# A change to a kernel

A Trainium2 kernel in raw Bass. Each change is traced through the code before it is run; then its result is given, and at the end why.

## The inputs

The reference program's inputs, by name, type and shape:

~~~text
x: float32 [32, 64, 128]
ctx_1024: float32 [32, 64, 128]
mask_BxS2_bf1: bool [32, 64]
L0_xattn_sa_wq: float32 [128, 1024]
L0_xattn_sa_bq: float32 [1024]
L0_xattn_sa_wk: float32 [128, 1024]
L0_xattn_sa_bk: float32 [1024]
L0_xattn_sa_wv: float32 [128, 1024]
L0_xattn_sa_bv: float32 [1024]
L0_xattn_sa_wo: float32 [1024, 128]
L0_xattn_sa_bo: float32 [128]
L0_xattn_ca_wq: float32 [128, 1024]
L0_xattn_ca_bq: float32 [1024]
L0_xattn_ca_wk: float32 [128, 1024]
L0_xattn_ca_bk: float32 [1024]
L0_xattn_ca_wv: float32 [128, 1024]
L0_xattn_ca_bv: float32 [1024]
L0_xattn_ca_wo: float32 [1024, 128]
L0_xattn_ca_bo: float32 [128]
L0_xattn_ffn_w1: float32 [128, 512]
L0_xattn_ffn_b1: float32 [512]
L0_xattn_ffn_w2: float32 [512, 128]
L0_xattn_ffn_b2: float32 [128]
L0_xattn_ln1_g: float32 [128]
L0_xattn_ln1_b: float32 [128]
L0_xattn_ln2_g: float32 [128]
L0_xattn_ln2_b: float32 [128]
L0_xattn_ln3_g: float32 [128]
L0_xattn_ln3_b: float32 [128]
L1_xattn_Wq: float32 [128, 1024]
L1_xattn_Wk: float32 [128, 1024]
L1_xattn_Wv: float32 [128, 1024]
L1_xattn_Wo: float32 [1024, 128]
L1_xattn_ln_gamma: float32 [128]
L1_xattn_ln_beta: float32 [128]
~~~

## The kernel

This version passes the check below. Parts that the changes do not touch are left out, as marked.

~~~python
from contextlib import ExitStack
import numpy as np
import concourse.bass as bass
from concourse import mybir
ALU = mybir.AluOpType
ACT = mybir.ActivationFunctionType
F32 = mybir.dt.float32
F32R = mybir.dt.float32r
BF16 = mybir.dt.bfloat16
AX_X = mybir.AxisListType.X
B, S, E = 32, 64, 128
H, D = 16, 64
PAIRS = H // 2
UNITS = B // 2
CU = 2
CT = CU * 128
LAYERS = 3
N = LAYERS * UNITS
# ... lines 19 to 23 left out
FIRST, END = -2, N + 2
# ... lines 25 to 27 left out
def ffn_chunk(u):
    g = (u - 5) // 2
    return g if u % 2 and UNITS // 2 <= g < UNITS else None
# ... lines 31 to 36 left out
def rotary(u):
    return projected(u) is not None and projected(u) * 2 // UNITS == 2
def split_heads(u):
    return 2 * UNITS <= u < N
# ... lines 41 to 46 left out
def split_in(u):
    g = projected(u + 1)
    return g if u % 2 and g is not None and g * CU < 2 * UNITS else None
def by_head(u):
    return attends(u) and rotary(u)
def defers(u):
    return by_head(u) and u > 2 * UNITS - 1
def turned_by(u):
    return "AA" if by_head(u) or u >= N - 2 else "DD"
def rest_by_scalar(u):
    return by_head(u) and by_head(u + 1)
def gain_step(f):
# ... lines 59 to 64 stand in the diff
    values = [("V", j, "A") for j in range(2)] if attends(u) else []
    probabilities = [("P", j, turned_by(u)[j]) for j in range(2)] if turns(u) and not defers(u) else []
    deferred = [("PP", j, "A") for j in range(2)] if defers(u - 1) else []
    result = [("Y", 0, "D")] if finishes(u) else []
    project = []
# ... lines 70 to 80 stand in the diff
            + result + next_in
    if u == N - 2:
        return deferred + values + heads + probabilities + result
    if u % 2:
        return heads + values + probabilities + project + result
    return deferred + heads + turn_in + values + probabilities + project[:3] + result + project[3:]
class Tally:
    def __init__(self, events):
        self.events = {u: [tuple(e) for e in events(u)] for u in range(FIRST, END)}
    def before(self, u):
        return sum(len(self.events[v]) for v in range(FIRST, u))
    def at(self, u, *event):
        return self.before(u) + self.events[u].index(event) + 1
FILL = Tally(lambda u: [(n, j) for n, j, _ in fills(u)])
EMPTY_A = Tally(lambda u: [(n, j) for n, j, who in fills(u) if "A" in who])
EMPTY_D = Tally(lambda u: [(n, j) for n, j, who in fills(u) if "D" in who])
ALL_FILLS = [(u, n, j, who) for u in range(FIRST, END) for n, j, who in fills(u)]
# ... lines 98 to 124 left out
PSTEP = Tally(lambda u: residual_steps(u)
              + ([("fres",)] if ffn_chunk(u) is not None else [])
              + ([(n, 0) for n in (LN_STEPS[:2] if by_vector(u) else LN_STEPS + ["out"])] if finishes(u) else [])
              + ([("feps",), ("frstd",)] if ffn_chunk(u) is not None else []))
def rotations(name, j):
    return (0, 1) if (name, j) == ("Kr", 3) else (1,)
ROTATED = Tally(lambda u: [(n, j, v) for n, j, _ in fills(u) if n[1:] == "r" for v in rotations(n, j)])
def stat_step(u):
    return N - 1 if u == N - 2 else u
def vector_order(u):
    emptied = [("empty", at) for at, (_, _, who) in enumerate(fills(u)) if "D" in who]
    if not attends(u):
        weights = [("weights", 0), ("weights", 1)]
        return weights + emptied if u == FIRST else emptied + weights[1:] if u < 0 else emptied
    before = [("norm", j, u - 1) for j in range(1 if rest_by_scalar(u - 1) else 2)] if by_head(u - 1) else []
    maxima = [("max", 0)] + ([] if split_heads(u) else [("max", 1)])
    fgain = [("fgain", 0)] if gained(u) is not None else []
    fout = [("fout", 0)] if ffn_chunk(u - 2) is not None else []
    names = [fills(u)[at][0] for _, at in emptied]
    def those(*wanted):
        return [e for e, n in zip(emptied, names) if n in wanted]
    weights, more_weights = [("weights", 0)], [("weights", 1)]
    ffn = those("F2")
# ... lines 148 to 155 stand in the diff
        late = [("empty", len(fills(N - 2)) - 1, N - 2)]
        return maxima + [("shift", 0), ("shift", 1)] + late + [("norm", 0, u - 1), ("norm", 1, u - 1), ("sum", 0),
# ... lines 158 to 166 stand in the diff
    emptied = [(at, n, j) for at, (n, j, who) in enumerate(fills(u)) if "A" in who]
    first = ("PP",) if attends(u) and u >= N - 2 else ("PP", "O", "FT", "V")
    ahead = [e for e in emptied if e[1] in first or e[1] == "T" and u % 2 == 0]
    return ahead, [e for e in emptied if e not in ahead]
def build(nc, a, out):
    ctx = ExitStack()
    with ctx:
        def sb(name, shape, dt=F32):
            return ctx.enter_context(nc.sbuf_tensor(name, shape, dt))
        def psum(name):
            return ctx.enter_context(nc.psum_tensor(name, [128, 512], F32))
        def sem(name):
            return ctx.enter_context(nc.semaphore(name))
        X = sb("X", [128, UNITS, E])
        raw = sb("raw", [128, UNITS // CU, CU, 2 * S])
        xT_hi = sb("xT_hi", [128, 2, CU, 3 * S], F32R)
        xT_lo = sb("xT_lo", [128, 2, CU, 3 * S], F32R)
        cT_hi = sb("cT_hi", [128, UNITS // CU, CU, 3 * S], F32R)
        cT_lo = sb("cT_lo", [128, UNITS // CU, CU, 3 * S], F32R)
        w_raw = [sb(f"w{n}_raw", [128, H * D]) for n in "qkv"]
        w_hi = [sb(f"w{n}_hi", [128, H * D], F32R) for n in "qkv"]
        w_lo = [sb(f"w{n}_lo", [128, H * D], F32R) for n in "qkv"]
        wo = sb("wo", [128, 2, PAIRS, E])
# ... lines 190 to 193 left out
        bq, bk, bv = (columns[:, 2 * PAIRS * n:2 * PAIRS * n + 2 * PAIRS].rearrange("d (l p) -> d l p", l=2) for n in range(3))
# ... lines 195 to 197 left out
        bvwo = sb("bvwo", [128, 2, E])
# ... lines 199 to 204 left out
        valid = sb("valid", [128, LAYERS, UNITS])
# ... lines 206 to 218 left out
        z = sb("z", [128, 2, E])
        zn = sb("zn", [128, E])
        stat = sb("stat", [128, 6])
# ... lines 222 to 225 left out
        y_out = sb("y_out", [128, 2, E])
        x2 = sb("x2", [128, 4, E])
# ... lines 228 to 231 left out
        fres = sb("fres", [128, 2, E])
        fz = sb("fz", [128, 2, E])
        fstat = sb("fstat", [128, 2, 6])
        fmv = sb("fmv", [128, 2, 2])
        frstd = sb("frstd", [128, 2])
        ps_a = ctx.enter_context(nc.psum_tensor("ps_a", [128, 4, 512], F32))
        ps_p = [psum(f"ps_p{j}") for j in range(BANKS)]
        raw_loaded = [sem(f"raw{k}_loaded") for k in range(3)]
# ... lines 240 to 246 stand in the diff
        mask_loaded = sem("mask_loaded")
        w_loaded = [sem(f"w{n}_loaded") for n in "qkv"]
        wo_loaded = sem("wo_loaded")
        first_loaded = sem("first_loaded")
        w1_loaded = sem("w1_loaded")
        w_hi_ready = [sem(f"w{n}_hi_ready") for n in "qkv"]
        w_ready = [sem(f"w{n}_ready") for n in "qkv"]
        setup_pool = sem("setup_pool")
        setup_dve = sem("setup_dve")
        multiplied = sem("multiplied")
        bvwo_done = sem("bvwo_done")
        bvwo_read = sem("bvwo_read")
        filled = sem("filled")
        act_emptied = sem("act_emptied")
        dve_emptied = sem("dve_emptied")
        scored = sem("scored")
        shifted = sem("shifted")
        exped = sem("exped")
        normed = sem("normed")
        normed_rest = sem("normed_rest")
        weighted = sem("weighted")
        headed = sem("headed")
        dve_step = sem("dve_step")
        pool_step = sem("pool_step")
        repeated = sem("repeated")
        rotated = sem("rotated")
        stored = [sem(f"stored{v}") for v in range(2)]
        block = ctx.enter_context(nc.Block())
        prefix = ["L0_xattn_sa_", "L0_xattn_ca_", "L1_xattn_"]
        def weight(layer, which):
            return a[prefix[layer] + (("w" if layer < 2 else "W") + which)]
        def rows(ap):
            return ap.partition_broadcast(128)
# ... lines 280 to 290 stand in the diff
            return {(UNITS - 3, False): (1, 0), (UNITS - 2, False): (1, 1),
                    (2 * UNITS - 3, False): (2, 0), (2 * UNITS - 3, True): (2, 1), (2 * UNITS - 1, True): (2, 2)}\
                .get((u, after_input))
        def inputs_of(g):
            layer, place = g * CU // UNITS, g % (UNITS // CU)
            x = (xT_hi[:, g % 2, :, :], xT_lo[:, g % 2, :, :])
            return x, (cT_hi[:, place, :, :], cT_lo[:, place, :, :]) if layer else x
        def by_unit(columns):
            return columns.rearrange("e (u t) -> e u t", u=CU)
# ... lines 300 to 302 left out
        def products(layer):
            return turn[:, layer, :, :].rearrange("d a (p e) -> d (a p) e", e=E)
        def ring(u, at):
            return ps_p[(FILL.before(u) + at) % BANKS]
        def head_bank(u, b):
            return ring(u, head_at(u) + b) if heads_in_ring(u) else ps_a[:, 2 + b, :]
        def head_at(u):
            return [n for n, _, _ in fills(u)].index("O")
        @block.sync
        def _(sp):
            tokens = a["x"].rearrange("(u b) s e -> (b s) u e", b=2)
# ... lines 314 to 322 stand in the diff
            sp.dma_start(w_raw[2][:, :], weight(0, "v")).then_inc(w_loaded[2], 16)
            sp.dma_start(raw[:, 1, :, :], turned_x[:, 1, :, :]).then_inc(raw_loaded[1], 16)
            for layer in range(2):
                sp.dma_start(wo[:, layer, :, :], weight(layer, "o").rearrange("(p r) e -> r p e", r=128))\
                  .then_inc(wo_loaded, 16)
            sp.dma_start(raw[:, 2:UNITS // CU, :, :], turned_x[:, 2:UNITS // CU, :, :]).then_inc(raw_loaded[2], 16)
            sp.dma_start(across[:, :, :], rows(a["across"])).then_inc(const_loaded, 16)
            sp.dma_start(X[:, :, :], tokens).then_inc(x_loaded, 16)
            sp.dma_start(rope[:, :, :, :], a["rope"]).then_inc(const_loaded, 16)
            sp.dma_start(w1_raw, a["L0_xattn_ffn_w1"]).then_inc(w1_loaded, 16)
            sp.dma_start(w2[:, :, :], a["L0_xattn_ffn_w2"].rearrange("(c r) e -> r c e", r=128)).then_inc(w2_loaded, 16)
            result = out.rearrange("(u b) s e -> (b s) u e", b=2)
            for u in range(1, END + 1):
                if u in (1, UNITS + 1):
                    layer = u // UNITS
                    for n in range(3):
                        sp.wait_ge(w_ready[n], parts_ready(layer, n))
                        sp.dma_start(w_raw[n][:, :], weight(layer + 1, "qkv"[n])).then_inc(w_loaded[n], 16)
                if u == UNITS + 3:
                    sp.wait_ge(filled, FILL.at(UNITS + 1, "Y", 0))
                    sp.dma_start(wo[:, 0, :, :], weight(2, "o").rearrange("(p r) e -> r p e", r=128)).then_inc(wo_loaded, 16)
                if split_in(u) is not None and split_in(u) < UNITS // CU:
                    g = split_in(u)
                    if u == 1:
                        sp.wait_ge(first_split, 2)
                    sp.wait_ge(inputs_split, 2 * g)
                    of = slice(0 if u == 1 else g, g + 1)
                    sp.dma_start(raw[:, of, :, :], context[:, of, :, :]).then_inc(context_loaded, 16)
                done = u - 3
                if 2 * UNITS <= done < N:
                    if by_vector(u - 1):
                        sp.wait_ge(dve_step, VSTEP.at(u - 1, "out"))
                    else:
                        sp.wait_ge(pool_step, PSTEP.at(u - 1, "out", 0))
                    v = done % 2
                    sp.dma_start(result[:, done % UNITS:done % UNITS + 1, :], y_out[:, v:v + 1, :]).then_inc(stored[v], 16)
            for v in range(2):
                sp.wait_ge(stored[v], 16 * UNITS // 2)
        @block.tensor
        def _(pe):
            mm = nc.tensor.matmul
# ... lines 364 to 367 left out
            def scores(u):
                par, v, layer = u // 2 % 2, u % 2, u // UNITS
                if by_head(u - 1):
                    pe.wait_ge(exped, EXPED.before(u))
                elif SHIFTED.before(u):
                    pe.wait_ge(shifted, SHIFTED.before(u))
                if layer == 2:
                    pe.wait_ge(rotated, ROTATED.at(u - 1 - v, "Kr", 3, v))
# ... lines 376 to 378 left out
                if layer == 2:
                    if u == 2 * UNITS:
                        pe.wait_ge(setup_dve, FOLD)
                        pe.wait_ge(headed, HEADED.before(u))
# ... lines 383 to 414 left out
            def weight_values(u):
# ... lines 416 to 424 left out
                for p in range(PAIRS):
                    for g in range(2):
                        for b in range(2):
# ... lines 428 to 430 left out
                            before, last = last, mm(head_bank(u, b)[64 * c:64 * c + 64, 64 * p:64 * p + 64],
                                      vv[of, w % 2, c, p, :], probsT[of, p // HALF, q:q + 64],
                                      start=True, stop=True, skip_group_check=True)
                if heads_in_ring(u):
                    before.then_inc(filled, 1)
# ... lines 436 to 452 left out
            def fill(u, at, name, j):
                bank = ring(u, at)
                bank_free(u, at)
                if name == "T":
                    g = turned_in(u)
                    layer, first = g * CU // UNITS, g * CU % UNITS
                    if layer == 1:
                        pe.wait_ge(pool_step, PSTEP.at(g * CU + 1 - UNITS + 2, "out", 0))
                    else:
                        pe.wait_ge(dve_step, VSTEP.at(g * CU + 7 - UNITS, "fout", 1))
                    for k in range(CU):
                        last = nc.tensor.transpose(bank[:, 128 * k:128 * k + 128], X[:, first + k, :], eye[:, :])
                elif name == "V":
                    if j == 0 and u % UNITS == 0:
                        pe.wait_ge(w_ready[2], parts_ready(u // UNITS, 2))
# ... lines 468 to 475 left out
                elif name in ("P", "PP"):
# ... lines 477 to 486 left out
                elif name[0] in "QK":
                    n_w = "QK".index(name[0])
                    g = projected(u)
                    x = [s[:, :, 0:2 * S] for s in inputs_of(g)[n_w]]
                    if j == 0 and g == 0:
                        pe.wait_ge(first_split, 2)
                    elif j == 0 and (g * CU < UNITS or name == "K"):
                        pe.wait_ge(inputs_split, 2 * g)
                    elif j == 0:
                        pe.wait_ge(act_emptied, EMPTY_A.at(turn_in_step(g), "T", 0))
# ... lines 497 to 505 stand in the diff
                                             [s[:, of] for s in (w_hi[n_w], w_lo[n_w])], x)
                elif name == "Y":
                    if heads_in_ring(u):
                        for b in range(2):
# ... lines 510 to 515 left out
                    for p in range(PAIRS):
                        last = mm(bank[:, 0:E], headsT[:, p, :, :].rearrange("r b q -> r (b q)"), wo[:, layer % 2, p, :],
                                  start=(p == 0), stop=(p == PAIRS - 1))
                elif name == "FT":
# ... lines 520 to 523 left out
                elif name == "F1":
                    if j == 0:
                        pe.wait_ge(setup_pool, W1_SPLIT)
                        pe.wait_ge(act_emptied, EMPTY_A.at(u, "FT", 0))
                        pe.wait_ge(dve_emptied, EMPTY_D.at(u, "FT", 0))
# ... lines 529 to 533 left out
                else:
                    pe.wait_ge(act_emptied, EMPTY_A.at(u, "F1", 1))
                    pe.wait_ge(w2_loaded, 16)
                    for v in range(2):
                        for c in range(FC):
# ... lines 539 to 549 stand in the diff
            pe.wait_ge(setup_pool, EYES)
            keep_clock(8)
            for u in range(FIRST, END):
                if u in (0, READY):
# ... lines 554 to 572 stand in the diff
                bank = ring(u, at)
                act.wait_ge(filled, FILL.before(u) + at + 1)
                if name == "O":
                    ins = nc.scalar.activation(headsT[:, :, j, :], bank[:, :].rearrange("r (p q) -> r p q", q=S), ACT.Copy)
                elif name == "T":
                    g = turned_in(u)
                    ins = nc.scalar.activation(inputs_of(g)[0][0][:, :, 0:2 * S], by_unit(bank[:, 0:CT]), ACT.Copy)
                elif name == "FT":
                    ins = nc.scalar.activation(x2T_hi[:, :], bank[:, 0:CT], ACT.Copy)
                elif name == "V":
                    if u == N - 2:
                        act.wait_ge(filled, FILL.at(u, "O", 1))
                    ins = nc.scalar.activation(vv[:, u % 2, j, :, :].rearrange("k p d -> k (p d)"), bank[:, :], ACT.Copy)
                elif name in ("P", "PP"):
                    ins = nc.scalar.activation(probsT[:, j, :], bank[:, :], ACT.Copy)
                elif name in ("Q", "K"):
                    g = projected(u)
                    to, bias = (qT, bq) if name == "Q" else (kT, bk)
                    for k in range(2):
                        p = 2 * j + k
                        ins = nc.scalar.activation(to[:, g % 2, p, :], bank[:, CT * k:CT * k + CT], ACT.Identity,
                                                   bias=bias[:, g * CU // UNITS, p:p + 1])
                elif name == "F1":
                    for k in range(2):
                        c = 2 * j + k
                        ins = nc.scalar.activation(hT[:, c, :], bank[:, CT * k:CT * k + CT], ACT.Relu,
                                                   bias=b1[:, c:c + 1])
                ins.then_inc(act_emptied, 1)
            def heads_out(u):
                act.wait_ge(weighted, WEIGHTED.at(u))
                for b in range(2):
                    nc.scalar.activation(headsT[:, :, b, :], head_bank(u, b).rearrange("r (p q) -> r p q", q=S), ACT.Copy)\
                      .then_inc(headed, 1)
            def exponentials(u, j):
                if j == 0 and defers(u - 1):
                    act.wait_ge(filled, FILL.at(u, "PP", 1))
                if by_head(u):
                    act.wait_ge(dve_step, VSTEP.at(u, "max", 0) if split_heads(u) else VSTEP.at(u, "eighth"))
                    for n in range(8 * j, 8 * j + 8):
                        if split_heads(u):
                            scale, bank, k = 1.0, n % 4, n // 4
                            at = 4 * bank + k
                        else:
                            scale, bank, k = float(D) ** -0.5, n % 2, n // 2
                            at = PAIRS * bank + k
                        ins = nc.scalar.activation(probs[:, u % 2, n, :], ps_a[:, bank, 64 * k:64 * k + 64], ACT.Exp,
# ... lines 619 to 622 left out
                if split_heads(u):
# ... lines 624 to 627 left out
                nc.scalar.activation(p, p, ACT.Exp, scale=float(D) ** -0.5).then_inc(exped, 1)
            def normalise_rest(u):
                act.wait_ge(dve_step, VSTEP.at(u, "recip" if split_heads(u) else "rinv"))
                factor = inv if split_heads(u) else rinv
                for n in range(8, 16):
                    ins = nc.scalar.activation(probs[:, u % 2, n, :], probs[:, u % 2, n, :], ACT.Copy,
                                               scale=factor[:, u % 2, n:n + 1])
                ins.then_inc(normed_rest, 1)
            def split_high(u, after_input=False):
# ... lines 637 to 648 stand in the diff
                    if not after_input:
                        act.wait_ge(filled, FILL.before(u))
                    else:
                        act.wait_ge(filled, FILL.at(u, "K", 3) if n == 1 else FILL.at(u, "V", 1))
                ins = nc.scalar.activation(w_hi[n][:, :], w_raw[n][:, :], ACT.Copy)
                ins.then_inc(w_hi_ready[n], 1)
            for u in range(FIRST, END):
                if u != FIRST:
# ... lines 657 to 659 left out
                if by_head(u):
# ... lines 661 to 663 left out
                    for at, (name, j, who) in enumerate(fills(u)):
                        if "A" not in who:
# ... lines 666 to 669 left out
                        if (name, j) == (("F1", 1) if ffn_chunk(u) is not None else ("V", 1)):
# ... lines 671 to 675 left out
                if u == FIRST:
                    act.wait_ge(raw_loaded[0], 16)
                    nc.scalar.activation(xT_hi[:, 0, :, 0:2 * S], raw[:, 0, :, :], ACT.Copy).then_inc(first_split, 1)
# ... lines 679 to 684 left out
                    for j in range(2):
                        exponentials(u, j)
                if finishes(u) and not heads_in_ring(u):
                    heads_out(u)
                for at, name, j in behind:
# ... lines 690 to 699 stand in the diff
            def empty(u, at):
                name, j, _ = fills(u)[at]
                bank = ring(u, at)
                if name[1:] == "r":
                    if j >= 2:
                        dve.wait_ge(rotated, ROTATED.at(u, name, j - 2, 1))
                    elif ROTATED.before(u):
                        dve.wait_ge(rotated, ROTATED.at(u - 1, "Qr" if u % 2 else "Kr", j + 2, 1))
                if name in ("T", "FT"):
                    dve.wait_ge(act_emptied, EMPTY_A.at(u, name, j))
                else:
                    dve.wait_ge(filled, FILL.before(u) + at + 1)
                if name == "T":
                    g = turned_in(u)
                    hi, lo = inputs_of(g)[0]
                    ins = V.tensor_tensor(lo[:, :, 0:2 * S], by_unit(bank[:, 0:CT]), hi[:, :, 0:2 * S].bitcast(F32),
                                          ALU.subtract)
                elif name == "FT":
                    ins = V.tensor_tensor(x2T_lo[:, :], bank[:, 0:CT], x2T_hi[:, :].bitcast(F32), ALU.subtract)
                elif name in ("Q", "K"):
                    g = projected(u)
                    to, bias = (qT, bq) if name == "Q" else (kT, bk)
                    for k in range(2):
                        p = 2 * j + k
                        ins = V.tensor_scalar(to[:, g % 2, p, :], bank[:, CT * k:CT * k + CT],
                                              bias[:, g * CU // UNITS, p:p + 1], None, ALU.add)
                elif name[1:] == "r":
                    ins = V.tensor_tensor(turn[:, j % 2, :, :].rearrange("d a (h b t) -> d a h b t", h=2, t=S),
                                          bank[:, None, :].broadcast_to([128, 2, 512])
                                          .rearrange("d a (h b t) -> d a h b t", h=2, t=S),
                                          rope[:, "QK".index(name[0]), :, None, :].broadcast_to([128, 4, 4, S])
                                          .rearrange("d (a h) b t -> d a h b t", a=2), ALU.mult)
                elif name == "P":
# ... lines 733 to 735 left out
                elif name == "F2":
                    if ffn_chunk(u - 2) is not None:
                        dve.wait_ge(dve_step, VSTEP.at(u, "fout", 1))
                    dve.wait_ge(pool_step, PSTEP.at(u, "fres"))
                    ins = V.tensor_tensor(fz[:, :, :], bank[:, 0:2 * E].rearrange("t (v e) -> t v e", v=2),
                                          fres[:, :, :], ALU.add)
                elif name == "Y":
                    add, unit = res[:, None, :], (u - 2) % UNITS
                    if residual_steps(u):
                        dve.wait_ge(pool_step, PSTEP.at(u, "res"))
                    else:
                        dve.wait_ge(pool_step, PSTEP.at(u - 2, "out", 0))
                        add = X[:, unit:unit + 1, :]
                    ins = V.tensor_tensor(z[:, u % 2:u % 2 + 1, :], bank[:, None, 0:E], add, ALU.add)
                ins.then_inc(dve_emptied, 1)
                if name == "Y":
                    dve.wait_ge(dve_emptied, EMPTY_D.at(u, "Y", 0))
                    V.bn_stats(stat[:, :], z[:, u % 2, :]).then_inc(dve_step, 1)
                    dve.wait_ge(dve_step, VSTEP.at(stat_step(u), "stat", u))
                    V.bn_aggr(mv[:, u % 2, :], stat[:, :]).then_inc(dve_step, 1)
                    if by_vector(u):
# ... lines 757 to 759 left out
                        V.scalar_tensor_tensor(z[:, v, :], z[:, v, :], mv[:, v, 0:1], gain[:, 3, :],
                                               ALU.subtract, ALU.mult).then_inc(dve_step, 1)
                        dve.wait_ge(dve_step, VSTEP.at(u, "gain"))
                        dve.wait_ge(pool_step, PSTEP.at(u, "rstd", 0))
                        V.scalar_tensor_tensor(y_out[:, v, :], z[:, v, :], small[:, 1:2], shift_[:, 3, :],
                                               ALU.mult, ALU.add).then_inc(dve_step, 1)
# ... lines 766 to 772 left out
            def ffn_gain(u):
                for v in range(2):
                    dve.wait_ge(dve_step, VSTEP.at(gained(u), "fmv", v))
                    V.scalar_tensor_tensor(fz[:, v, :], fz[:, v, :], fmv[:, v, 0:1], gain[:, 2, :],
                                           ALU.subtract, ALU.mult).then_inc(dve_step, 1)
            def ffn_out(u):
                f = u - 2
                dve.wait_ge(pool_step, PSTEP.at(f, "frstd"))
                for v in range(2):
                    dve.wait_ge(dve_step, VSTEP.at(gain_step(f), "fgain", v))
                    V.scalar_tensor_tensor(X[:, (f - 5 + v) % UNITS, :], fz[:, v, :], frstd[:, v:v + 1], shift_[:, 2, :],
                                           ALU.mult, ALU.add).then_inc(dve_step, 1)
# ... lines 785 to 788 left out
            def maximum(u, j):
# ... lines 790 to 794 left out
                else:
                    V.tensor_reduce(top[:, PAIRS * j:PAIRS * j + PAIRS], score_heads(u, j), AX_X, ALU.max)\
                     .then_inc(dve_step, 1)
                    if by_head(u) and j == 1:
                        dve.wait_ge(dve_step, VSTEP.at(u, "max", 1))
                        V.tensor_scalar(top[:, :], top[:, :], -float(D) ** -0.5, None, ALU.mult).then_inc(dve_step, 1)
            def shift(u, j):
                if j == 0 and defers(u - 1):
                    dve.wait_ge(filled, FILL.at(u, "PP", 1))
                if j == 0 and u == N - 1:
                    dve.wait_ge(filled, FILL.at(u - 1, "P", 1))
                dve.wait_ge(dve_step, VSTEP.at(u, "max", 0 if split_heads(u) else j))
                if split_heads(u):
                    V.tensor_tensor(probs[:, u % 2, :, :].rearrange("q (f m) k -> q m f k", m=4)[:, 2 * j:2 * j + 2, :, :],
                                    score_heads(u, j),
                                    top[:, :].rearrange("q (m f) -> q m f", m=4)[:, 2 * j:2 * j + 2, :, None]
                                    .broadcast_to([128, 2, 4, S]), ALU.subtract).then_inc(shifted, 1)
# ... lines 812 to 815 left out
            def sums(u):
                beside_exponentials(u)
                dve.wait_ge(exped, EXPED.at(u, 1))
                V.tensor_reduce(total[:, :], probs[:, u % 2, :, :], AX_X, ALU.add).then_inc(dve_step, 1)
                dve.wait_ge(dve_step, VSTEP.at(u, "sum"))
                V.reciprocal(inv[:, u % 2, :], total[:, :]).then_inc(dve_step, 1)
                if split_heads(u):
# ... lines 823 to 825 left out
                V.tensor_scalar(rinv[:, u % 2, :], inv[:, u % 2, :], valid[:, u // UNITS, unit:unit + 1], None, ALU.mult)\
                 .then_inc(dve_step, 1)
            def normalise(u, j):
                if j == 0:
                    dve.wait_ge(dve_step, VSTEP.at(u, "recip" if split_heads(u) else "rinv"))
                p = probs[:, u % 2, 8 * j:8 * j + 8, :]
                factor = inv if split_heads(u) else rinv
                V.tensor_tensor(p, p, factor[:, u % 2, 8 * j:8 * j + 8, None].broadcast_to([128, 8, S]), ALU.mult)\
                 .then_inc(normed, 1)
            def split_rest(u, after_input):
# ... lines 836 to 847 stand in the diff
                 .then_inc(w_ready[n], 1)
            def masks(units):
                V.tensor_scalar(mask[:, 1, units, :, :], mask_u8[:, units, :, :], -NEG, NEG, ALU.mult, ALU.add)\
                 .then_inc(setup_dve, 1)
            def causal_masks(units, ready):
                dve.wait_ge(setup_dve, ready)
                n = units.stop - units.start
                V.tensor_tensor(mask[:, 0, units, :, :].rearrange("q u b k -> q (u b) k"),
                                mask[:, 1, units, :, :].rearrange("q u b k -> q (u b) k"),
                                causal[:, None, :].broadcast_to([128, 2 * n, S]), ALU.min).then_inc(setup_dve, 1)
            def keys_at_all(kind, units, masked, count):
                dve.wait_ge(setup_dve, masked)
                for b in range(2):
                    of = slice(64 * b, 64 * b + 64)
                    V.tensor_reduce(valid[of, kind, units], mask[of, kind, units, b, :], AX_X, ALU.max).then_inc(setup_dve, 1)
                dve.wait_ge(setup_dve, count - 1)
                V.tensor_scalar(valid[:, kind, units], valid[:, kind, units], NEG / 2, None, ALU.is_gt).then_inc(setup_dve, 1)
                dve.wait_ge(setup_dve, count)
            def beside_exponentials(u):
# ... lines 867 to 875 left out
                elif u == 8:
                    for i in range(4):
                        of = slice(32 * i, 32 * i + 32)
                        V.tensor_copy(fold[of, :].rearrange("r (two c) -> r two c", two=2),
                                      eye_bf[of, None, of].broadcast_to([32, 2, 32])).then_inc(setup_dve, 1)
# ... lines 881 to 915 left out
        def _(pool):
            G = nc.gpsimd
# ... lines 918 to 926 left out
            def split_inputs(u):
# ... lines 928 to 934 left out
                else:
                    pool.wait_ge(context_loaded, 16 * (UNITS // CU - 2))
                from_raw = raw[:, g % (UNITS // CU), :, :]
                G.tensor_copy(hi[:, :, 0:2 * S], from_raw).then_inc(inputs_split, 1)
                pool.wait_ge(inputs_split, 2 * g - 1)
                G.tensor_tensor(lo[:, :, 0:2 * S], from_raw, hi[:, :, 0:2 * S].bitcast(F32), ALU.subtract)\
# ... lines 941 to 943 left out
            def rotate(u, groups):
                for j in groups:
                    name, to = ("Kr", kT) if u % 2 else ("Qr", qT)
                    pool.wait_ge(dve_emptied, EMPTY_D.at(u, name, j))
                    parts = rotations(name, j)
                    for v in parts:
                        of = slice(128 * v, 128 * v + 128) if len(parts) == 2 else slice(0, CT)
                        G.tensor_tensor(to[:, projected(u) % 2, 2 * j:2 * j + 2, of], *[t[:, :, of] for t in turned(j)],
                                        ALU.add).then_inc(rotated, 1)
            def residual(u):
# ... lines 954 to 959 stand in the diff
                chain(u, "rbias")
# ... lines 961 to 976 stand in the diff
                G.tensor_copy(w_hi[2][:, :], w_raw[2][:, :]).then_inc(w_hi_ready[2], 1)
                pool.wait_ge(w_hi_ready[2], parts_ready(1, 2))
                G.tensor_tensor(w_lo[2][:, :], w_raw[2][:, :], w_hi[2][:, :].bitcast(F32), ALU.subtract).then_inc(w_ready[2], 1)
            def layer_norm(u, src, stats, dst, n, eps):
                tt = G.tensor_tensor
                settled(u, "eps", 0)
                tt(small[:, 0:1], stats[:, 1:2], epsilon[:, eps:eps + 1], ALU.add).then_inc(pool_step, 1)
# ... lines 984 to 988 left out
                tt(small[:, 2:3], stats[:, 0:1], small[:, 1:2], ALU.mult).then_inc(pool_step, 1)
                tt(zn[:, :], src, small[:, 1:2].broadcast_to([128, E]), ALU.mult).then_inc(pool_step, 1)
                chain(u, "scaled", 0)
                tt(zn[:, :], zn[:, :], small[:, 2:3].broadcast_to([128, E]), ALU.subtract).then_inc(pool_step, 1)
                chain(u, "norm", 0)
                tt(zn[:, :], zn[:, :], gain[:, n, :], ALU.mult).then_inc(pool_step, 1)
                chain(u, "gain", 0)
                tt(dst, zn[:, :], shift_[:, n, :], ALU.add).then_inc(pool_step, 1)
            def step(u):
# ... lines 998 to 1008 left out
                if ffn_chunk(u) is not None:
                    k = (u - 5) % 4
                    G.tensor_tensor(fres[:, :, :], x2[:, k:k + 2, :], b2[:, None, :].broadcast_to([128, 2, E]),
                                    ALU.add).then_inc(pool_step, 1)
                if rotary(u):
# ... lines 1014 to 1022 left out
                if ffn_chunk(u) is not None:
                    pool.wait_ge(dve_step, VSTEP.at(u, "fmv", 1))
                    G.tensor_tensor(frstd[:, :], fmv[:, :, 1], epsilon[:, 0:1].broadcast_to([128, 2]), ALU.add)\
                     .then_inc(pool_step, 1)
                    chain(u, "feps")
                    G.tensor_tensor(frstd[:, :], frstd[:, :], minus_half[:, :].broadcast_to([128, 2]), ALU.pow)\
                     .then_inc(pool_step, 1)
            def before_2():
                pool.wait_ge(w1_loaded, 16)
                G.tensor_copy(w1_hi[:, :], w1_raw).then_inc(setup_pool, 1)
                pool.wait_ge(setup_pool, W1_SPLIT - 1)
# ... lines 1034 to 1040 stand in the diff
            for t in (eye, eye_bf):
                G.affine_select(out=t[:, :], in_=t[:, :], compare_op=ALU.not_equal, fill=1.0, base=0,
                                pattern=[[-1, 128]], channel_multiplier=1).then_inc(setup_pool, 1)
            G.memset(minus_half[:, :], -0.5)
            G.memset(epsilon[:, 0:1], 1e-12)
            G.memset(epsilon[:, 1:2], 1e-3)
            G.memset(causal[:, :], 0.0).then_inc(setup_pool, 1)
            for b in range(2):
                pool.wait_ge(setup_pool, EYES + 1 + b)
                c = causal[64 * b:64 * b + 64, :]
                G.affine_select(out=c, in_=c, compare_op=ALU.is_ge, fill=NEG, base=0,
# ... lines 1052 to 1059 stand in the diff
_INS = ['x', 'ctx_1024', 'mask_BxS2_bf1',
        'L0_xattn_sa_wq', 'L0_xattn_sa_bq', 'L0_xattn_sa_wk', 'L0_xattn_sa_bk', 'L0_xattn_sa_wv', 'L0_xattn_sa_bv',
        'L0_xattn_sa_wo', 'L0_xattn_sa_bo', 'L0_xattn_ca_wq', 'L0_xattn_ca_bq', 'L0_xattn_ca_wk', 'L0_xattn_ca_bk',
        'L0_xattn_ca_wv', 'L0_xattn_ca_bv', 'L0_xattn_ca_wo', 'L0_xattn_ca_bo', 'L0_xattn_ffn_w1', 'L0_xattn_ffn_b1',
        'L0_xattn_ffn_w2', 'L0_xattn_ffn_b2', 'L0_xattn_ln1_g', 'L0_xattn_ln1_b', 'L0_xattn_ln2_g', 'L0_xattn_ln2_b',
        'L0_xattn_ln3_g', 'L0_xattn_ln3_b', 'L1_xattn_Wq', 'L1_xattn_Wk', 'L1_xattn_Wv', 'L1_xattn_Wo',
        'L1_xattn_ln_gamma', 'L1_xattn_ln_beta']
def rotary_tables():
    inv_freq = (1.0 / 10000.0 ** (np.arange(0, D, 2, dtype=np.float32) / np.float32(D))).astype(np.float32)
# ... lines 1069 to 1071 left out
    return np.ascontiguousarray(np.stack([keys * np.float32(D ** -0.5), keys], axis=1))
# ... lines 1073 to 1094 left out
~~~

## The check

Each version is built for the chip and then run in the instruction-level simulator with its race detector on. The run must end, and the outputs must be finite and agree with the reference within bounds. A version can fail by a data race, a semaphore race, a deadlock, NaN or inf, wrong values, a read of memory that it has not written, or a refusal by the build. The simulator fills memory that was never written with NaN and refuses most reads of bytes that still belong to an earlier tile.

## Change 1, to the kernel above

~~~diff
--- before.py
+++ after.py
@@ -59,6 +59,10 @@
     return f + 1 if f >= 2 * UNITS - 3 else f
 def gained(u):
     return next((f for f in (u - 1, u) if ffn_chunk(f) is not None and gain_step(f) == u), None)
+def key_takers(u):
+    if u < 0:
+        return "AAAD" if u == FIRST else "ADAD"
+    return "AAAD" if u % 2 and 8 < u < UNITS + 5 and u != UNITS - 1 else "AAAA"
 def fills(u):
     heads = [("O", b, "D" if u >= N and b else "A") for b in range(2)] if heads_in_ring(u) else []
     turn_in = [("T", 0, "AD")] if u % 2 == 0 and UNITS <= 2 * (u // 2 + 1) and projected(u) is not None and not by_head(u) else []
@@ -70,11 +74,13 @@
     if projected(u) is not None:
         name = "K" if u % 2 else "Q"
         for j in range(4):
-            project.append((name + "r", j, "D") if rotary(u) else (name, j, ("AAAD" if u == FIRST else "ADAD" if u < 0 else "AAAA")[j]))
+            project.append((name + "r", j, "D") if rotary(u) else (name, j, key_takers(u)[j]))
     next_in = [("T", 0, "AD")] if u % 2 and by_head(u + 1) else []
     if by_head(u):
         ffn = [("FT", 0, "AD")], [("F1", 0, "A"), ("F1", 1, "A")], [("F2", 0, "D")]
         into, inside, outof = ffn if ffn_chunk(u) is not None else ([], [], [])
+        if not heads:
+            return into + project + result + values + inside + outof + probabilities + next_in
         return deferred + into + project[:2] + heads + project[2:] + values + inside + result + outof + probabilities + next_in
     if ffn_chunk(u) is not None:
         return [("FT", 0, "AD")] + values + probabilities + [("F1", 0, "A"), ("F1", 1, "A")] + project + [("F2", 0, "D")] \
@@ -148,8 +154,10 @@
     stat = [("fstat", 0)] if ffn else []
     if by_head(u):
         late, fout = (fout, []) if ffn else ([], fout)
-        return fout + fgain + maxima + those("FT") + those("Qr", "Kr") + before + [("sum", 0)] + more_weights + late + those("Y") \
-            + ffn + those("T") + stat
+        rotated, end = those("Qr", "Kr"), before + [("sum", 0)] + more_weights + late
+        if not split_heads(u):
+            return fout + fgain + maxima + those("FT") + rotated + those("Y") + end + ffn + those("T") + stat
+        return fout + fgain + maxima + those("FT") + rotated + end + those("Y") + ffn + those("T") + stat
     if u == N - 2:
         return maxima + [("shift", 0), ("shift", 1)] + before + [("sum", 0)]
     if u == N - 1:
@@ -158,9 +166,9 @@
                                                                ("norm", 0, u), ("norm", 1, u)] + those("Y")
     head = maxima + before + those("FT") + ([] if u % 2 else those("T")) + [("shift", 0), ("shift", 1)] + those("P")
     if by_head(u + 1):
-        return head + [("sum", 0), ("norm", 0, u)] + weights + [("norm", 1, u)] + fout + more_weights + ffn + those("Y", "T") + stat
+        return head + [("sum", 0), ("norm", 0, u)] + weights + [("norm", 1, u)] + fout + ffn + those("Y") + more_weights + those("T") + stat
     if u % 2:
-        return head + [("sum", 0), ("norm", 0, u), ("norm", 1, u)] + weights + fout + ffn + stat + fgain + those("Y")
+        return head + [("sum", 0), ("norm", 0, u)] + those("K") + [("norm", 1, u)] + weights + fout + ffn + stat + fgain + those("Y")
     return head + [("sum", 0), ("norm", 0, u), ("norm", 1, u)] + weights + those("Y")
 VSTEP = Tally(vector_steps)
 def scalar_order(u):
@@ -240,7 +248,7 @@
         context_loaded = sem("context_loaded")
         first_split = sem("first_split")
         inputs_split = sem("inputs_split")
-        half_loaded = sem("half_loaded")
+        half_loaded = [sem(f"half_{n}_loaded") for n in "qk"]
         x_loaded = sem("x_loaded")
         w2_loaded = sem("w2_loaded")
         const_loaded = sem("const_loaded")
@@ -280,11 +288,12 @@
         N_CONST = 2
         EYES, CAUSAL, W1_SPLIT = 4, 7, 9
         MULTIPLIED = 4
+        BIAS_STEPS = (1, 5)
         READY = 4
         FIRST_MASKED, FIRST_VALID, MASKED, FOLD = 2, 5, 7, 23
         VALID = {4: (0, slice(4, 10), 10), 5: (0, slice(10, 16), 13), 6: (1, slice(0, 8), 16), 7: (1, slice(8, 16), 19)}
         def parts_ready(layer, n):
-            return layer + (2 if n == 0 else 1)
+            return layer + (2 if n < 2 else 1)
         def new_weights(u, after_input=False):
             if u < 0:
                 return {(-2, False): (0, 0), (-2, True): (0, 1), (-1, True): (0, 2)}.get((u, after_input))
@@ -314,9 +323,9 @@
             turned_x, context = (a[n].rearrange("e (g u t) -> e g u t", u=CU, t=2 * S) for n in ("x_turned", "ctx_turned"))
             first, second = slice(0, H * D // 2), slice(H * D // 2, H * D)
             sp.dma_start(raw[:, 0, :, :], turned_x[:, 0, :, :]).then_inc(raw_loaded[0], 16)
-            sp.dma_start(w_raw[0][:, first], weight(0, "q")[:, first]).then_inc(half_loaded, 16)
-            sp.dma_start(w_raw[0][:, second], weight(0, "q")[:, second]).then_inc(w_loaded[0], 16)
-            sp.dma_start(w_raw[1][:, :], weight(0, "k")).then_inc(w_loaded[1], 16)
+            for n in range(2):
+                sp.dma_start(w_raw[n][:, first], weight(0, "qk"[n])[:, first]).then_inc(half_loaded[n], 16)
+                sp.dma_start(w_raw[n][:, second], weight(0, "qk"[n])[:, second]).then_inc(w_loaded[n], 16)
             sp.dma_start(columns[:, :], a["columns"]).then_inc(first_loaded, 16)
             sp.dma_start(mask_u8[:, :, :, :], a["mask_BxS2_bf1"].rearrange("(u b) k -> u b k", b=2).partition_broadcast(128))\
               .then_inc(mask_loaded, 16)
@@ -497,9 +506,9 @@
                         pe.wait_ge(dve_emptied, EMPTY_D.at(turn_in_step(g), "T", 0))
                     if j == 0:
                         if g * CU % UNITS == 0:
-                            pe.wait_ge(w_ready[n_w], parts_ready(g * CU // UNITS, n_w) - (1 if name == "Q" and g == 0 else 0))
-                    if (name, j, g) == ("Q", 2, 0):
-                        pe.wait_ge(w_ready[0], 2)
+                            pe.wait_ge(w_ready[n_w], parts_ready(g * CU // UNITS, n_w) - (1 if g == 0 else 0))
+                    if (j, g) == (2, 0):
+                        pe.wait_ge(w_ready[n_w], 2)
                     for k in range(2):
                         of = slice(256 * j + k, 256 * j + 256, 2) if name[1:] == "r" else slice(128 * (2 * j + k), 128 * (2 * j + k) + 128)
                         last = split_product(by_unit(bank[:, CT * k:CT * k + CT]),
@@ -539,11 +548,10 @@
                             last = mm(bank[:, E * v:E * v + E], hT[:, c, 128 * v:128 * v + 128], w2[:, c, :],
                                       start=(c == 0), stop=(c == FC - 1))
                 last.then_inc(filled, 1)
-            def bias_of_values():
-                for layer in range(2):
-                    pe.wait_ge(multiplied, MULTIPLIED * (layer + 1))
-                    mm(ps_a[:, 2 + layer, 0:E], valid[:, 2, 0:1].broadcast_to([128, 128]), products(layer)[:, 0, :],
-                       start=True, stop=True).then_inc(bvwo_done, 1)
+            def bias_of_values(layer):
+                pe.wait_ge(multiplied, MULTIPLIED * (layer + 1))
+                mm(ps_a[:, 2 + layer, 0:E], valid[:, 2, 0:1].broadcast_to([128, 128]), products(layer)[:, 0, :],
+                   start=True, stop=True).then_inc(bvwo_done, 1)
             def keep_clock(n):
                 for _ in range(n):
                     mm(ps_a[:, 0, 0:128], eye[:, :], eye[:, :], start=True, stop=True)
@@ -554,19 +562,19 @@
                     pe.wait_ge(setup_dve, MASKED if u else FIRST_MASKED)
                 if attends(u) and u != N - 1:
                     scores(u)
-                if u == 2:
-                    pe.wait_ge(bvwo_read, 2)
+                if u - 1 in BIAS_STEPS:
+                    pe.wait_ge(bvwo_read, BIAS_STEPS.index(u - 1) + 1)
                 if finishes(u) and not heads_in_ring(u):
                     weight_values(u)
                 for at, (name, j, _) in enumerate(fills(u)):
-                    if (u, name, j) == (N - 2, "P", 0):
+                    if (u, name, j) == (N - 2, "Y", 0):
                         scores(N - 1)
                     if (name, j) == ("O", 0):
                         weight_values(u)
                     elif name != "O":
                         fill(u, at, name, j)
-                if u == 1:
-                    bias_of_values()
+                if u in BIAS_STEPS:
+                    bias_of_values(BIAS_STEPS.index(u))
         @block.scalar
         def _(act):
             def empty(u, at, name, j):
@@ -637,12 +645,12 @@
                 if new_weights(u, after_input) is None:
                     return
                 layer, n = new_weights(u, after_input)
-                if (layer, n) == (0, 0):
-                    act.wait_ge(half_loaded, 16)
-                    nc.scalar.activation(w_hi[0][:, 0:H * D // 2], w_raw[0][:, 0:H * D // 2], ACT.Copy).then_inc(w_hi_ready[0], 1)
-                    act.wait_ge(w_loaded[0], 16)
-                    nc.scalar.activation(w_hi[0][:, H * D // 2:H * D], w_raw[0][:, H * D // 2:H * D], ACT.Copy)\
-                      .then_inc(w_hi_ready[0], 1)
+                if layer == 0 and n < 2:
+                    act.wait_ge(half_loaded[n], 16)
+                    nc.scalar.activation(w_hi[n][:, 0:H * D // 2], w_raw[n][:, 0:H * D // 2], ACT.Copy).then_inc(w_hi_ready[n], 1)
+                    act.wait_ge(w_loaded[n], 16)
+                    nc.scalar.activation(w_hi[n][:, H * D // 2:H * D], w_raw[n][:, H * D // 2:H * D], ACT.Copy)\
+                      .then_inc(w_hi_ready[n], 1)
                     return
                 act.wait_ge(w_loaded[n], 16 * (layer + 1))
                 if layer:
@@ -690,10 +698,10 @@
                     empty(u, at, name, j)
                     if (name, j) == ("K", 3) or (name, j, u) == ("K", 2, -1):
                         split_high(u, after_input=True)
-                if u == 1:
-                    for layer in range(2):
-                        act.wait_ge(bvwo_done, layer + 1)
-                        nc.scalar.activation(bvwo[:, layer, :], ps_a[:, 2 + layer, 0:E], ACT.Copy).then_inc(bvwo_read, 1)
+                if u in BIAS_STEPS:
+                    layer = BIAS_STEPS.index(u)
+                    act.wait_ge(bvwo_done, layer + 1)
+                    nc.scalar.activation(bvwo[:, layer, :], ps_a[:, 2 + layer, 0:E], ACT.Copy).then_inc(bvwo_read, 1)
         @block.vector
         def _(dve):
             V = nc.vector
@@ -836,12 +844,12 @@
                 if new_weights(u, after_input) is None:
                     return
                 layer, n = new_weights(u, after_input)
-                if (layer, n) == (0, 0):
+                if layer == 0 and n < 2:
                     for k in range(2):
                         half = slice(H * D // 2 * k, H * D // 2 * (k + 1))
-                        dve.wait_ge(w_hi_ready[0], k + 1)
-                        V.tensor_tensor(w_lo[0][:, half], w_raw[0][:, half], w_hi[0][:, half].bitcast(F32), ALU.subtract)\
-                         .then_inc(w_ready[0], 1)
+                        dve.wait_ge(w_hi_ready[n], k + 1)
+                        V.tensor_tensor(w_lo[n][:, half], w_raw[n][:, half], w_hi[n][:, half].bitcast(F32), ALU.subtract)\
+                         .then_inc(w_ready[n], 1)
                     return
                 dve.wait_ge(w_hi_ready[n], parts_ready(layer, n))
                 V.tensor_tensor(w_lo[n][:, :], w_raw[n][:, :], w_hi[n][:, :].bitcast(F32), ALU.subtract)\
@@ -954,6 +962,8 @@
                 layer, unit = (u - 2) // UNITS, (u - 2) % UNITS
                 if u > 2:
                     pool.wait_ge(dve_emptied, EMPTY_D.at(u - 1, "Y", 0))
+                if u == UNITS + 2:
+                    pool.wait_ge(bvwo_read, 2)
                 settled(u, "rbias")
                 G.tensor_tensor(zn[:, :], bvwo[:, layer, :], valid[:, layer, unit:unit + 1].broadcast_to([128, E]), ALU.mult)\
                  .then_inc(pool_step, 1)
@@ -961,16 +971,15 @@
                 G.tensor_tensor(zn[:, :], zn[:, :], bo[:, layer, :], ALU.add).then_inc(pool_step, 1)
                 chain(u, "rbo")
                 G.tensor_tensor(res[:, :], zn[:, :], X[:, unit, :], ALU.add).then_inc(pool_step, 1)
-            def bias_products():
+            def bias_products(layer):
                 pool.wait_ge(first_loaded, 16)
                 pool.wait_ge(wo_loaded, 32)
-                for layer in range(2):
-                    t, done = products(layer), MULTIPLIED * layer
-                    G.tensor_tensor(t, wo[:, layer, :, :], bv[:, layer, :, None].broadcast_to([128, PAIRS, E]), ALU.mult)\
-                     .then_inc(multiplied, 1)
-                    for k, n in enumerate((4, 2, 1)):
-                        pool.wait_ge(multiplied, done + k + 1)
-                        G.tensor_tensor(t[:, 0:n, :], t[:, 0:n, :], t[:, n:2 * n, :], ALU.add).then_inc(multiplied, 1)
+                t, done = products(layer), MULTIPLIED * layer
+                G.tensor_tensor(t, wo[:, layer, :, :], bv[:, layer, :, None].broadcast_to([128, PAIRS, E]), ALU.mult)\
+                 .then_inc(multiplied, 1)
+                for k, n in enumerate((4, 2, 1)):
+                    pool.wait_ge(multiplied, done + k + 1)
+                    G.tensor_tensor(t[:, 0:n, :], t[:, 0:n, :], t[:, n:2 * n, :], ALU.add).then_inc(multiplied, 1)
             def split_values():
                 pool.wait_ge(filled, FILL.at(UNITS - 1, "V", 1))
                 pool.wait_ge(w_loaded[2], 32)
@@ -1034,7 +1043,7 @@
                 G.tensor_tensor(w1_lo[:, :], w1_raw, w1_hi[:, :].bitcast(F32), ALU.subtract).then_inc(setup_pool, 1)
                 pool.wait_ge(const_loaded, 16 * N_CONST)
                 pool.wait_ge(x_loaded, 16)
-                pool.wait_ge(bvwo_read, 2)
+                pool.wait_ge(bvwo_read, 1)
             G.memset(eye[:, :], 0.0).then_inc(setup_pool, 1)
             G.memset(eye_bf[:, :], 0.0).then_inc(setup_pool, 1)
             pool.wait_ge(setup_pool, 2)
@@ -1052,8 +1061,8 @@
                                 pattern=[[-1, S]], channel_multiplier=1).then_inc(setup_pool, 1)
             pool.wait_ge(setup_pool, CAUSAL)
             for u in range(FIRST, END):
-                if u == 1:
-                    bias_products()
+                if u in BIAS_STEPS:
+                    bias_products(BIAS_STEPS.index(u))
                 if u == 2:
                     before_2()
                 step(u)
~~~

### Trace

**Step 1. The hunks, in order.**
- `key_takers`: K3 of odd u in 9, 11, 13, 17, 19 goes from the scalar engine to the vector engine; touches the ring banks, kT, `act_emptied`, `dve_emptied`.
- `fills`: uses it; by-head steps without ring heads get a new order with Y before V.
- `vector_order`, by-head: Y before `end` when not `split_heads`. By_head(u+1) branch: F2 and Y before `more_weights`. Odd branch: `those("K")` between the two norms.
- `half_loaded` becomes two semaphores; `BIAS_STEPS`; `parts_ready` is layer+2 for n<2.
- SP: wk arrives in two halves.
- PE: K of g=0 waits on halves; `bias_of_values(layer)` runs at u=1 and 5 (ps_a banks 2, 3); `bvwo_read` waits at u=2 and 6; scores(47) now precede Y of u=46 instead of P0.
- ACT: halves for wk; the bvwo copy at u=1 and 5. DVE: w_lo of wk in halves.
- Pool: `bvwo_read` wait at u=18, `bias_products(layer)`, `before_2` waits for 1.

**Step 2. Does the vector engine issue K3 once, in tally order?** UNITS=16, N=48. At u=9 the fills are V0 V1 P0 P1 K0 K1 K2 K3 Y. The D events are P0, P1, K3, Y. The odd branch gives `those("P")`, sum, norm 0, `those("K")`, norm 1, weights, Y, so the same order, and `EMPTY_D` counts agree. Layer 2 begins with chunk g=16; taking step pairs from g=0 at u=-2,-1, rotary covers u=30..45, so by_head(u+1) begins at 29, and 9..19 all take this branch. `ffn_chunk` starts at u=21, outside `u < UNITS + 5`. For other odd u `those("K")` is empty.

**Step 3. Can K3 on the vector engine deadlock or race?** DVE reaches it after `sums`, which waits for `exped` of u. ACT's exponentials of u need only shifts of u, already issued. PE fills K3 without needing DVE beyond P1's release. Next step u=10: with four ring banks P0 would follow K3; DVE's K3(9) needs nothing of u=10. The write `to[:, g % 2, p, :]` at u=9 has g=5, slot 1, p=6,7; the last readers of slot 1 are scores(6) and scores(7), ahead of the fill on PE, where matmuls complete in order as the Trainium skill's TensorE page states. `filled` closes that direction. In the other direction scores(10) must wait for `dve_emptied`; lines 376 to 378 are left out. The printed precedent is u=-1, whose K1 and K3 are already D, so those lines must know the vector engine at least there. This stays a residual risk.

**Step 4. Does ACT lose a call that hung on K3?** `if (name, j) == ("K", 3)` triggers `split_high(u, after_input=True)`. `new_weights` has after-input entries only for u=-2, -1, 29, 31. At 9..19 the call would return at once, so nothing is lost. 13 has `(13, False)`, which is not called there.

**Step 5. Halved wk.** SP sends half to `half_loaded[1]` and half to `w_loaded[1]`, 16 each on separate semaphores. ACT waits for each before copying its half; `w_hi_ready[1]` reaches 1, 2. DVE waits for k+1 and brings `w_ready[1]` to 2. PE: j=0 waits 2-1=1, columns 0..255; j=1 256..511, still the first half; j=2 waits for 2. Layer 1: `w_hi_ready` 3 = parts_ready(1,1); `w_loaded` 32. SP at u=1 waits for parts_ready(0,1)=2 before overwriting w_raw[1], and DVE's second half follows ACT's, so all readers are done. The counts close; no old 1 remains in a printed line for n=1.

**Step 6. Bias for layer 1 at u=5.** Pool enters u=5, writes `products(1)` in turn[:,1], `multiplied` 5..8; PE at the end of u=5 waits for 8. Pool's products need only `first_loaded` and `wo_loaded`, so no cycle with step(5). PE writes ps_a bank 3. Is ACT still reading bank 3 in heads_out(5)? Y is the last fill of u=5 and contracts all of headsT, so PE must have waited for `headed`; the wait itself sits in left-out lines 510 to 515, but headsT is written by those same reads of banks 2 and 3. Scores of layer 0 use banks 0 and 1. ACT waits for `bvwo_done` 2, copies, and `bvwo_read` becomes 2; PE waits for 2 at u=6 before weight_values(6) reuses banks 2 and 3. At u=2 it waits for 1. That closes the bank.

**Step 7. Other readers of what moved.** Pool's residual uses bvwo[:,0] for u=2..17 after `before_2` waits for 1, and bvwo[:,1] from u=18 after `pool.wait_ge(bvwo_read, 2)`. wo[:,1] is not reloaded; the reload at u=19 hits wo[:,0]. valid[:,2,0] is a different byte range from the kinds 0 and 1 that DVE writes at u=4..7. turn is next written by DVE at u=30, behind `filled` increments that follow the bias matmul on PE.

**Step 8. New order at u=30 and 31.** The branch drops `deferred`: is PP lost? `defers(u-1)` needs u-1 ≥ 32, hence u ≥ 33. `head_bank` outside the ring uses ps_a banks 2 and 3, which split-head scores occupy from u=32, so the branch fits 30 and 31. D events at 31: FT, Kr0..3, Y, F2, T. DVE: FT, Kr, Y, norms, sum, F2, T. They agree. At 30: Qr0..3, Y, both ways.

**Step 9. Cycle through Y before V?** PE's Y needs `headed`; ACT's heads_out needs `weighted`, issued by `weight_values(u)` before the fills. Whether ACT calls heads_out before emptying V lies in left-out lines 661 to 675. If it came only after V1, PE would stop at Y; the printed lines do not show that. DVE's sum waits for exped(u,1), which may follow F1; F1's bank would come from Y, now emptied before sum, so that edge is looser than before. Pool's `res` needs only Y(u-1). No cycle appears in print.

**Step 10. u=29.** D fills: FT, P0, P1, F2, Y, T; DVE: FT, P, F2, Y, then `more_weights`, T. In order. `more_weights` is (2,1), waiting for `w_hi_ready[1]`, which ACT gives after K3; K of layer 2 uses it at u=31.

**Step 11. Scores(47) later.** At u=46 the fills are PP, V, O, P0, P1, Y. P needs norms of 45, which DVE issues in `before` with no wait on scores(47). V and O are emptied by ACT after exponentials(46), which need shifts of 46 and the fill of PP1. DVE's sum(46) waits for exped(46). Maxima of 47 come after, when PE has passed P1. `shift` already waits for P1, so it holds as well.

**Step 12. Weighing.** No fault is shown. The riskiest new access is PE's write of ps_a bank 3 at u=5, closed afterwards by `pe.wait_ge(bvwo_read, BIAS_STEPS.index(u - 1) + 1)`. Left open by unseen lines are the `dve_emptied` wait in scores (a race) and ACT's place for heads_out at u=30 (a deadlock). The forecast is a pass.

Verdict before the run: it passes the check (chance of passing: 76 in 100).

### Result

The version passed the check.

## Why change 1 passed

A near version failed with a data race:

~~~text
PsumBankConflict: PSUM bank conflict (core 0): Activation READ(ps_p3) and the earlier DVE READ(ps_p3) both use PSUM bank 7, partitions 0-31, and nothing orders them: the earlier instruction is DVE instruction #13 and engine Activation is only synchronized with DVE instructions through #8.
[cut]
~~~

From that version to this one:

~~~diff
--- before.py
+++ after.py
@@ -62,6 +62,6 @@
 def key_takers(u):
     if u < 0:
-        return ("A", "A", "A", "D") if u == FIRST else ("A", "D", "A", "AD")
-    return ("A", "A", "A", "AD") if u % 2 and ffn_chunk(u) is None else ("A", "A", "A", "A")
+        return "AAAD" if u == FIRST else "ADAD"
+    return "AAAD" if u % 2 and 8 < u < UNITS + 5 and u != UNITS - 1 else "AAAA"
 def fills(u):
     heads = [("O", b, "D" if u >= N and b else "A") for b in range(2)] if heads_in_ring(u) else []
@@ -597,5 +597,5 @@
                     g = projected(u)
                     to, bias = (qT, bq) if name == "Q" else (kT, bk)
-                    for k in range(1 if key_takers(u)[j] == "AD" else 2):
+                    for k in range(2):
                         p = 2 * j + k
                         ins = nc.scalar.activation(to[:, g % 2, p, :], bank[:, CT * k:CT * k + CT], ACT.Identity,
@@ -728,5 +728,5 @@
                     g = projected(u)
                     to, bias = (qT, bq) if name == "Q" else (kT, bk)
-                    for k in range(1 if key_takers(u)[j] == "AD" else 0, 2):
+                    for k in range(2):
                         p = 2 * j + k
                         ins = V.tensor_scalar(to[:, g % 2, p, :], bank[:, CT * k:CT * k + CT],
~~~

The easiest place to break is emptying a K bank on two engines. Here `key_takers` gives each K fill a single letter per position, as in `"AAAD"` and `"ADAD"`. With `for k in range(2):` on both sides, whichever engine takes the bank reads both halves. K3 at u=9, 11, 13, 17 and 19 therefore has DVE as its only reader.

The near version used `"AD"` for K3. ACT took k=0 and DVE took k=1 of the same bank, each waiting only for `filled`. The halves are disjoint columns, yet the message reports two reads of `ps_p3`, bank 7, partitions 0-31, with Activation synchronized with DVE only through #8 and the DVE read at #13. The pair is likely K3 at u=-1, since the message does not name the fill.

The deciding rule is that two engines may not touch one PSUM bank and quadrant unordered, reads included. The message states it, and the Trainium skill's PSUM page agrees, with ScalarE-read beside VectorE-read measured as an error.

Other `"AD"` fills, T and FT, stay legal because DVE first does `dve.wait_ge(act_emptied, EMPTY_A.at(u, name, j))`. The split K branch had only the `filled` wait. No chip run is shown.

The trace in hindsight. The forecast was right. Step 2 decided it by placing K3 wholly among the vector engine's events, but it never asked whether two engines could read one bank unordered, the fault the near version had. Step 9 has one false remark: it calls the edge from Y to F1 looser than before. With four ring banks the old order at u=31 gave the two F1 fills the banks of Kr2 and Kr3, so a wait of F1 on Y's bank is new, and it makes no cycle through `sum` because `vector_order` now empties Y before `end`. No other false step was found. Step 3 (the `dve_emptied` wait in scores), step 6 (the `headed` wait) and step 9 (the place of `heads_out`) rested on left-out lines. The pass shows that, in this run, none of them raised a race or a deadlock.

To carry over. When a change divides the emptying of one PSUM bank between ScalarE and VectorE, check for a wait between the two reads, because disjoint columns and a shared wait on the producer do not order them.
